# A change to a kernel

A Trainium2 kernel in Tile for eight cores. Each change is traced through the code before it is run; then its result is given, and at the end why.

## The inputs

From the reference program:

~~~python
kernel_name = 'mk_sandwich_d1_jaxref_r8_baf5f8'
~~~

The reference program's inputs, by name, type and shape, before any split over the cores:

~~~text
L0_attn_x: bfloat16 [4, 1024, 128]
L0_attn_w_qkv: bfloat16 [384, 128]
L0_attn_w_out: bfloat16 [128, 128]
L0_attn_sorf_signs: bfloat16 [16, 4, 3, 64]
L0_attn_sorf_scales: bfloat16 [16, 4, 64]
L0_ffn_gate_w: bfloat16 [8, 128]
L0_ffn_gate_b: bfloat16 [8]
L0_ffn_w1: bfloat16 [8, 128, 512]
L0_ffn_b1: bfloat16 [8, 512]
L0_ffn_w2: bfloat16 [8, 512, 128]
L0_ffn_b2: bfloat16 [8, 128]
~~~

## The kernel

This version passes the check below.

~~~python
import numpy as np
import ml_dtypes
import concourse.bass as bass
import concourse.tile as tile
from concourse import mybir
from concourse.libnrt import (
    PhysicalAddress,
    get_dma_mask_from_physical,
    logical_to_physical_core_id,
)
F32 = mybir.dt.float32
BF16 = mybir.dt.bfloat16
ACT = mybir.ActivationFunctionType
OP = mybir.AluOpType
AX = mybir.AxisListType
POOL = mybir.EngineType.Pool
NT = 512
NJ = 4
NH = 16
HD = 8
NM = 32
NE = 8
def input_shard_spec():
    return {"L0_attn_x": (("core_a", "core_b"), "hbm", None)}
def _hadamard(n):
    h = np.array([[1.0]])
    while h.shape[0] < n:
        h = np.block([[h, h], [h, -h]])
    return h
def _consts():
    packs = []
    for group in (_const_a(), _const_b()):
        cols, parts, off = {}, [], 0
        for name, arr in group:
            full = np.zeros((128, arr.shape[1]), np.float32)
            full[: arr.shape[0]] = arr
            cols[name] = (off, arr.shape[1], arr.shape[0])
            off += arr.shape[1]
            parts.append(full)
        packs.append((cols, np.concatenate(parts, axis=1).astype(ml_dtypes.bfloat16)))
    return packs
def _const_a():
    return [("ident", np.eye(128)), ("center", np.eye(128) - 1.0 / 128)]
def _const_b():
    h64 = _hadamard(64)
    e16 = np.zeros((NH, 128))
    e16[np.arange(128) // HD, np.arange(128)] = 1.0
    hmask = np.zeros((128, NH))
    hmask[np.arange(128), np.arange(128) // HD] = 1.0
    smask = np.zeros((128, 4, 9))
    for p in range(128):
        smask[p, p // NM, :] = 1.0
    return [
        ("e16", e16),
        ("h64", h64),
        ("h8rep", np.tile(h64[:, :HD], (1, NH))),
        ("hmask", hmask),
        ("hmaskS", hmask / 4096.0),
        ("smask", np.tile(smask.reshape(128, 36), (1, 4))),
    ]
def _rope():
    freqs = 10000.0 ** (-np.arange(0, HD, 2, dtype=np.float64) / HD)
    out = np.zeros((2, 128, 2, NT), np.float32)
    j, p = np.meshgrid(np.arange(NJ), np.arange(128), indexing="ij")
    sign = np.where(np.arange(128) % 2 == 0, -1.0, 1.0)[:, None]
    for half in range(2):
        pos = np.maximum(half * NT + 4 * p.ravel() + j.ravel() - 1, 0)
        d = np.arange(128) % HD
        ang = freqs[d // 2][:, None] * pos[None, :]
        out[half, :, 0] = np.cos(ang)
        out[half, :, 1] = sign * np.sin(ang)
    return out.reshape(2, 128, 2 * NT).astype(ml_dtypes.bfloat16)
def _route(arm, rank):
    base = arm.logical - arm.logical % 8
    src = arm.pa.phys
    dst = logical_to_physical_core_id(base + rank, arm.node_id_4, trn_type="TRN2")
    pa = PhysicalAddress.from_phys(dst)
    return pa.pnc, pa.rid, get_dma_mask_from_physical(src, dst)
STAGES = (
    [(e, 0, 2) for e in range(8)]
    + [(e, 2, 2) for e in range(6)]
    + [(6, 2, 1), (7, 2, 1), (6, 3, 1), (7, 3, 1)]
)
def kernel(tc, ins, outs):
    nc = tc.nc
    x_d = ins["L0_attn_x"]
    out_d = outs[0]
    (colsA, packA), (colsB, packB) = _consts()
    packA_d = nc.inline_tensor(packA, name="cpacka")
    packB_d = nc.inline_tensor(packB, name="cpackb")
    rope_d = nc.inline_tensor(_rope(), name="ropetab")
    zrow_d = nc.inline_tensor(np.zeros((1, NE * 512), ml_dtypes.bfloat16), name="zrow")
    with (
        tc.sbuf_pool(name="w", bufs=1) as wp,
        tc.sbuf_pool(name="s", bufs=1) as sp,
        tc.sbuf_pool(name="h", bufs=8) as hp,
        tc.psum_pool(name="ps", bufs=8) as pp,
        tc.manual_schedule(
            engines={POOL, mybir.EngineType.PE, mybir.EngineType.Activation, mybir.EngineType.DVE}
        ),
    ):
        def sb(shape, dt, name):
            return sp.tile(shape, dt, name=name)
        def ps(shape, dt=F32, name="b"):
            return pp.tile(shape, dt, name=name, tag="b")
        srx = wp.tile([128, 2, 144], BF16, name="srx")
        gbuf = wp.tile([128, 8, 256], BF16, name="gbuf")
        grow = [wp.tile([64, 8, 256], BF16, name=f"grow{j}") for j in range(2)]
        with tc.collective(
            replica_groups=[list(range(8))], shared_outs=[srx[:], gbuf[:], grow[0][:], grow[1][:]], sems=4
        ) as cc:
            wkv = wp.tile([128, 2, 128], BF16, name="wkv")
            nc.scalar.dma_start(
                out=wkv[:], in_=ins["L0_attn_w_qkv"][128:384, :].rearrange("(t o) e -> o t e", t=2)
            )
            cstA = wp.tile([128, packA.shape[1]], BF16, name="cstA")
            nc.sync.dma_start(out=cstA[:], in_=packA_d[:, :])
            x_sb = wp.tile([128, NJ, 128], BF16, name="x_sb")
            nc.sync.dma_start(
                out=x_sb[:],
                in_=x_d.rearrange("c l e -> (c l) e").rearrange("(p j) e -> p j e", j=NJ),
            )
            sg = wp.tile([NH, 192], BF16, name="sg")
            nc.scalar.dma_start(
                out=sg[:],
                in_=ins["L0_attn_sorf_signs"][:, 0, :, :].rearrange("h k p -> h (k p)"),
            )
            cstB = wp.tile([128, packB.shape[1]], BF16, name="cstB")
            nc.scalar.dma_start(out=cstB[:], in_=packB_d[:, :])
            gx = wp.tile([128, NM], BF16, name="gx")
            nc.gpsimd.dma_start(
                out=gx[:],
                in_=ins["L0_attn_sorf_scales"][:, 0:1, 0:NM].broadcast_to([NH, HD, NM]),
            )
            s1b = wp.tile([128, 1], BF16, name="s1b")
            nc.gpsimd.dma_start(
                out=s1b[:], in_=ins["L0_attn_sorf_signs"][:, 0, 0:1, 0:HD].rearrange("h o d -> h d o")
            )
            half = nc.sync.partition_id() % 2
            rope = wp.tile([128, 2, NT], BF16, name="rope")
            nc.sync.dma_start(
                out=rope[:].rearrange("p a t -> p (a t)"),
                in_=rope_d[bass.ds(half, 1), :, :].rearrange("o p t -> (o p) t"),
            )
            wq = wp.tile([128, 128], BF16, name="wq")
            nc.sync.dma_start(out=wq[:], in_=ins["L0_attn_w_qkv"][0:128, :])
            wo = wp.tile([128, 128], BF16, name="wo")
            nc.sync.dma_start(out=wo[:], in_=ins["L0_attn_w_out"][:, :])
            gw = wp.tile([NE, 128], BF16, name="gw")
            nc.sync.dma_start(out=gw[:], in_=ins["L0_ffn_gate_w"][:, :])
            gbc = wp.tile([NE, 1], BF16, name="gbc")
            nc.sync.dma_start(out=gbc[:], in_=ins["L0_ffn_gate_b"].rearrange("(e o) -> e o", o=1))
            b2r = wp.tile([128, 256], BF16, name="b2r")
            nc.gpsimd.memset(b2r[:], 0.0)
            for i in range(2):
                nc.sync.dma_start(
                    out=b2r[NE * i : NE * i + NE, 128 * i : 128 * i + 128], in_=ins["L0_ffn_b2"][:, :]
                )
            wl = wp.tile([128, NE, 512], BF16, name="wl")
            w1 = [wp.tile([128, 2, 512], BF16, name=f"w1_{i}") for i in range(4)]
            w2 = [wp.tile([128, 2, 4, 128], BF16, name=f"w2_{i}") for i in range(4)]
            for i in range(4):
                e2 = slice(2 * i, 2 * i + 2)
                nc.sync.dma_start(
                    out=w1[i][0:127], in_=ins["L0_ffn_w1"][e2, 0:127, :].rearrange("e d h -> d e h")
                )
                nc.sync.dma_start(out=w1[i][127:128], in_=ins["L0_ffn_b1"][e2, :].unsqueeze(0))
                if i == 0:
                    nc.sync.dma_start(
                        out=wl[127:128], in_=zrow_d[:, :].rearrange("o (e h) -> o e h", e=NE)
                    )
                if i % 2 == 0:
                    e4 = slice(2 * i, 2 * i + 4)
                    nc.sync.dma_start(
                        out=wl[0:127, e4, :],
                        in_=ins["L0_ffn_w1"][e4, 127:128, :].rearrange("e o h -> o e h").broadcast_to([127, 4, 512]),
                    )
            def fold(e, engine):
                w = w1[e // 2][:, e % 2, :]
                engine.tensor_tensor(w, w, wl[:, e, :], op=OP.subtract)
            def C(name):
                tile_, cols = (cstA, colsA) if name in colsA else (cstB, colsB)
                o, n, r = cols[name]
                return tile_[0:r, o : o + n]
            ident = C("ident")
            zero = sb([128, NT], BF16, "zero")
            nc.vector.memset(zero[:], 0.0)
            def spin(n):
                pz = ps([128, NT])
                for _ in range(n):
                    nc.tensor.matmul(pz[:], lhsT=zero[:, 0:128], rhs=zero[:], start=True, stop=True)
            spin(6)
            eps = sb([128, 1], F32, "eps")
            nc.gpsimd.memset(eps[:], 1e-5)
            nc.scalar.preload_act_table_set("natural_log_exp_and_others")
            mhalf = sb([128, NJ], F32, "mhalf")
            nc.gpsimd.memset(mhalf[:], -0.5)
            identf = sb([128, 128], F32, "identf")
            nc.gpsimd.tensor_copy(identf[:], ident)
            def inv_sqrt(out, var, **bias):
                nc.scalar.activation(out, var, ACT.Ln, **bias)
                nc.scalar.activation(out, out, ACT.Exp, scale=-0.5)
            def rstd(var, n, name):
                ve = sb([128, n], F32, name + "_ve")
                nc.vector.tensor_scalar(ve[:], var, 1e-5, None, op0=OP.add)
                r = sb([128, n], F32, name)
                nc.gpsimd.tensor_tensor(r[:], ve[:], mhalf[:, 0:n], op=OP.pow)
                return r
            pt = ps([128, 2, 128], BF16)
            for t in range(2):
                nc.tensor.transpose(pt[:, t, :], wkv[:, t, :], ident)
            wT = sb([128, 2, 128], BF16, "wT")
            nc.scalar.copy(wT[:], pt[:])
            px = ps([128, NJ, 128], BF16)
            for j in range(NJ):
                nc.tensor.transpose(px[:, j, :], x_sb[:, j, :], ident)
            def swapped(out, w):
                wp_ = w.rearrange("p (i two) -> p i two", two=2)
                op_ = out.rearrange("p (i two) -> p i two", two=2)
                for two in range(2):
                    nc.tensor.matmul(
                        op_[:, :, two], lhsT=C("center"), rhs=wp_[:, :, 1 - two], start=True, stop=True
                    )
            psg = ps([64, 2, 128])
            for t in range(2):
                nc.tensor.matmul(
                    psg[:, t, :], lhsT=sg[:, 64 * (t + 1) : 64 * (t + 2)], rhs=C("e16"), start=True, stop=True
                )
            pc = ps([128, 256])
            nc.tensor.matmul(
                pc[:], lhsT=C("center"), rhs=wT[:].rearrange("p t o -> p (t o)"), start=True, stop=True
            )
            psw = ps([128, 128])
            swapped(psw[:], wT[:, 0, :])
            st = sb([128, NJ, 6], F32, "st")
            mv = sb([128, NJ, 2], F32, "mv")
            for j in range(NJ):
                nc.vector.bn_stats(st[:, j, :], x_sb[:, j, :])
            xT = sb([128, NJ, 128], BF16, "xT")
            nc.scalar.copy(xT[:], px[:])
            for j in range(NJ):
                nc.vector.bn_aggr(mv[:, j, :], st[:, j, :])
            wch = sb([128, 256], BF16, "wch")
            nc.scalar.copy(wch[:], pc[:])
            wsw = sb([128, 128], BF16, "wsw")
            nc.scalar.copy(wsw[:], psw[:])
            xTf = xT[:].rearrange("p j t -> p (j t)")
            r1 = sb([128, NJ], F32, "r1")
            inv_sqrt(r1[:], mv[:, :, 1], bias=eps[:])
            a1 = sb([64, 128], BF16, "a1")
            nc.vector.tensor_tensor(a1[:], psg[:, 0, :], C("h8rep"), op=OP.mult)
            s3x = sb([64, 128], F32, "s3x")
            nc.vector.tensor_copy(s3x[:], psg[:, 1, :])
            vxe = sb([128, NJ], F32, "vxe")
            gs = sb([128, NM], BF16, "gs")
            nc.gpsimd.tensor_tensor(gs[:], gx[:], s1b[:].broadcast_to([128, NM]), op=OP.mult)
            gm = sb([128, NH, NM], BF16, "gm")
            nc.gpsimd.tensor_tensor(
                gm[:],
                C("hmaskS").unsqueeze(2).broadcast_to([128, NH, NM]),
                gs[:].unsqueeze(1).broadcast_to([128, NH, NM]),
                op=OP.mult,
            )
            dg = sb([128, NJ, 128], BF16, "dg")
            nc.gpsimd.tensor_tensor(
                dg[:],
                ident.unsqueeze(1).broadcast_to([128, NJ, 128]),
                r1[:].unsqueeze(2).broadcast_to([128, NJ, 128]),
                op=OP.mult,
            )
            def rotate(out, src, h):
                c = slice(256 * h, 256 * h + 256)
                nc.vector.tensor_tensor(out[:], src[:], rope[:, :, c], op=OP.mult)
            pb = ps([64, 128])
            nc.tensor.matmul(pb[:], lhsT=C("h64"), rhs=a1[:], start=True, stop=True)
            wcl = sb([128, 256], BF16, "wcl")
            nc.vector.tensor_tensor(wcl[:], pc[:], wch[:], op=OP.subtract)
            a2 = sb([64, 128], BF16, "a2")
            nc.vector.tensor_tensor(a2[:], pb[:], s3x[:], op=OP.mult)
            pk_ = [ps([128, 2, 256]) for _ in range(2)]
            kt = [sb([128, 2, 256], BF16, f"kt{h}") for h in range(2)]
            for h in range(2):
                c = slice(256 * h, 256 * h + 256)
                nc.tensor.matmul(pk_[h][:, 0, :], lhsT=wch[:, 0:128], rhs=xTf[:, c], start=True, stop=True)
                nc.tensor.matmul(pk_[h][:, 1, :], lhsT=wsw[:], rhs=xTf[:, c], start=True, stop=True)
            ptq = ps([128, 128], BF16)
            nc.tensor.transpose(ptq[:], wq[:], ident)
            wqT = sb([128, 128], BF16, "wqT")
            nc.scalar.copy(wqT[:], ptq[:])
            pcm = ps([128, NH, NM])
            nc.tensor.matmul(
                pcm[:], lhsT=a2[:], rhs=C("h64")[:, 0:NM].unsqueeze(1).broadcast_to([64, NH, NM]), start=True, stop=True
            )
            rotate(kt[0], pk_[0], 0)
            wbd = sb([128, NH, NM], BF16, "wbd")
            nc.vector.tensor_tensor(wbd[:], pcm[:], gm[:], op=OP.mult)
            wbdf = wbd[:].rearrange("p h m -> p (h m)")
            pkv = [ps([128, 2, 256]) for _ in range(2)]
            ksq = sb([128, NJ, 128], F32, "ksq")
            for jj in range(2):
                for n, ww in enumerate((wch, wcl)):
                    for i in range(2):
                        nc.tensor.matmul(
                            pkv[jj][:, i, :], lhsT=xT[:, 2 * jj + i, :], rhs=ww[:],
                            start=(n == 0 and i == 0), stop=(n == 1 and i == 1),
                        )
                for i in range(2):
                    j = 2 * jj + i
                    nc.scalar.activation(
                        ksq[:, j, :], pkv[jj][:, i, 0:128], ACT.Square, scale=r1[:, j : j + 1]
                    )
            pqw = ps([128, 2, 128])
            wqh = sb([128, 2, 128], BF16, "wqh")
            nc.gpsimd.tensor_scalar(vxe[:], mv[:, :, 1], 1e-5, None, op0=OP.add)
            xc = sb([128, NJ, 128], F32, "xc")
            nc.gpsimd.tensor_tensor(
                xc[:], x_sb[:], mv[:, :, 0:1].broadcast_to([128, NJ, 128]), op=OP.subtract
            )
            kphi = sb([128, NJ, NT], BF16, "kphi")
            nraw = sb([128, NJ, NH], F32, "nraw")
            enk = sb([128, NJ, NH], F32, "enk")
            wv = sb([128, NJ, NH], F32, "wv")
            vext = sb([128, NJ, NH, 9], F32, "vext")
            vhi = sb([128, NJ, 144], BF16, "vhi")
            vlo = sb([128, NJ, 144], BF16, "vlo")
            vf = vext[:].rearrange("p j h c -> p j (h c)")
            def norm_sum(jj):
                sl = slice(2 * jj, 2 * jj + 2)
                nc.vector.tensor_reduce(
                    nraw[:, sl, :],
                    ksq[:, sl, :].rearrange("p j (h d) -> p j h d", d=HD),
                    axis=AX.X,
                    op=OP.add,
                )
            def norm_exp(jj):
                sl = slice(2 * jj, 2 * jj + 2)
                nc.scalar.activation(enk[:, sl, :], nraw[:, sl, :], ACT.Exp, scale=-0.5)
                nc.gpsimd.tensor_copy(vext[:, sl, :, 8], enk[:, sl, :])
            def value_weight(jj):
                sl = slice(2 * jj, 2 * jj + 2)
                nc.vector.tensor_tensor(
                    wv[:, sl, :], enk[:, sl, :], r1[:, sl].unsqueeze(2).broadcast_to([128, 2, NH]), op=OP.mult
                )
            def value_half(jj):
                sl = slice(2 * jj, 2 * jj + 2)
                nc.vector.tensor_tensor(
                    vext[:, sl, :, 0:8],
                    pkv[jj][:, :, 128:256].rearrange("p j (h d) -> p j h d", d=HD),
                    wv[:, sl, :].unsqueeze(3).broadcast_to([128, 2, NH, HD]),
                    op=OP.mult,
                )
            def value_split(jj, engine):
                sl = slice(2 * jj, 2 * jj + 2)
                engine.tensor_copy(vhi[:, sl, :], vf[:, sl, :])
                engine.tensor_tensor(vlo[:, sl, :], vf[:, sl, :], vhi[:, sl, :], op=OP.subtract)
            def kfeat(j):
                pk = ps([128, NT])
                c = slice(128 * (j % 2), 128 * (j % 2) + 128)
                for n in range(2):
                    nc.tensor.matmul(
                        pk[:], lhsT=kt[j // 2][:, n, c], rhs=wbdf, start=(n == 0), stop=(n == 1)
                    )
                nc.scalar.activation(kphi[:, j, :], pk[:], ACT.Exp, scale=r1[:, j : j + 1])
            kfeat(0)
            rotate(kt[1], pk_[1], 1)
            norm_sum(0)
            norm_sum(1)
            norm_exp(0)
            norm_exp(1)
            kfeat(1)
            nc.tensor.matmul(pqw[:, 0, :], lhsT=C("center"), rhs=wqT[:], start=True, stop=True)
            swapped(pqw[:, 1, :], wqT[:])
            nc.vector.tensor_copy(wqh[:], pqw[:])
            pxn = ps([128, NJ, 128])
            for j in range(NJ):
                nc.tensor.matmul(pxn[:, j, :], lhsT=x_sb[:, j, :], rhs=dg[:, j, :], start=True, stop=True)
            value_weight(0)
            value_weight(1)
            value_half(0)
            value_split(0, nc.gpsimd)
            value_half(1)
            value_split(1, nc.vector)
            xnT = sb([128, NT], BF16, "xnT")
            def xn_copy(h):
                nc.scalar.copy(
                    xnT[:, 256 * h : 256 * h + 256], pxn[:, 2 * h : 2 * h + 2, :].rearrange("p j t -> p (j t)")
                )
            xn_copy(0)
            kfeat(2)
            kfeat(3)
            xn_copy(1)
            pwo = ps([128, 128])
            nc.tensor.matmul(pwo[:], lhsT=wo[:], rhs=C("center"), start=True, stop=True)
            woT = sb([128, 128], F32, "woT")
            pq, qt, qsq = [], [], []
            def q_rows(h):
                pq.append(ps([128, 2, 256]))
                qt.append(sb([128, 2, 256], BF16, f"qt{h}"))
                qsq.append(sb([128, 256], BF16, f"qsq{h}"))
                for n in range(2):
                    nc.tensor.matmul(
                        pq[h][:, n, :], lhsT=wqh[:, n, :], rhs=xnT[:, 256 * h : 256 * h + 256], start=True, stop=True
                    )
            q_rows(0)
            pS = ps([128, 4, 36])
            order = [(0, 0), (1, 0), (2, 0), (0, 1), (1, 1), (2, 1), (3, 0), (3, 1)]
            for j, n in order:
                for hb in range(4):
                    nc.tensor.matmul(
                        pS[:, hb, :],
                        lhsT=kphi[:, j, hb * 128 : (hb + 1) * 128],
                        rhs=(vhi, vlo)[n][:, j, hb * 36 : (hb + 1) * 36],
                        start=((j, n) == order[0] and hb == 0),
                        stop=((j, n) == order[-1] and hb == 3),
                    )
            rotate(qt[0], pq[0], 0)
            nc.scalar.activation(qsq[0][:], pq[0][:, 0, :], ACT.Square)
            sme = sb([128, 2, 144], BF16, "sme")
            sloc = sb([128, 144], F32, "sloc")
            pSf = pS[:].rearrange("p a b -> p (a b)")
            nc.vector.tensor_tensor(sme[:, 0, :], pSf, C("smask"), op=OP.mult)
            nc.vector.tensor_tensor(sloc[:], pSf, C("smask"), op=OP.mult)
            nc.vector.tensor_tensor(sme[:, 1, :], sloc[:], sme[:, 0, :], op=OP.subtract)
            fold(0, nc.gpsimd)
            for arm in tc.SwitchCoreId([POOL], n=128):
                pid_, rid_, mask_ = _route(arm, (arm.logical % 8) ^ 1)
                cc.remote_dma(
                    srx[:], sme[:], remote_sem=cc.sems[0], pid=pid_, routing_id=rid_, dma_engine_mask=mask_
                )
                cc.wait_inc(cc.sems[0], bin(mask_).count("1"), acquire=[srx[:]])
            H = range(2)
            qphi = sb([128, 4, NT], BF16, "qphi")
            po = [None, None]
            def qfeat(h, g):
                c = slice(256 * h, 256 * h + 256)
                pk = ps([128, 2, 256])
                for q in range(2):
                    hb = 2 * g + q
                    for n in range(2):
                        nc.tensor.matmul(
                            pk[:, q, :], lhsT=wbdf[:, hb * 128 : (hb + 1) * 128], rhs=qt[h][:, n, :],
                            start=(q == 0 and n == 0), stop=(q == 1 and n == 1),
                        )
                nc.scalar.activation(qphi[:, 2 * g : 2 * g + 2, c], pk[:], ACT.Exp)
            def omat(h, src, blocks=range(4)):
                for hb in blocks:
                    for i in range(2):
                        j = 2 * h + i
                        for n in range(2):
                            po_started.setdefault(h, 0)
                            po_started[h] += 1
                            nc.tensor.matmul(
                                po[h][:, i, hb * 4 : hb * 4 + 4, :],
                                lhsT=qphi[:, hb, j * 128 : (j + 1) * 128],
                                rhs=src[:, n, hb * 36 : (hb + 1) * 36],
                                start=po_started[h] == 1,
                                stop=po_started[h] == 32,
                            )
            po_started = {}
            gwf = sb([NE, 128], F32, "gwf")
            nc.gpsimd.tensor_tensor(
                gwf[:], gw[:], gw[:, 127:128].broadcast_to([NE, 128]), op=OP.subtract
            )
            nc.gpsimd.tensor_copy(gwf[:, 127:128], gbc[:])
            gws = sb([NE, 2, 128], BF16, "gws")
            nc.gpsimd.tensor_copy(gws[:, 0, :], gwf[:])
            nc.gpsimd.tensor_tensor(gws[:, 1, :], gwf[:], gws[:, 0, :], op=OP.subtract)
            eq = sb([128, NJ, NH], F32, "eq")
            def qnorm_mm(h):
                pn[h] = ps([128, 2, NH])
                for i in range(2):
                    nc.tensor.matmul(
                        pn[h][:, i, :], lhsT=qsq[h][:, i * 128 : (i + 1) * 128], rhs=C("hmask"), start=True, stop=True
                    )
            def qnorm(h):
                nc.vector.tensor_scalar(
                    eq[:, 2 * h : 2 * h + 2, :], pn[h][:], 174.0, 2.0 * float(np.log(32e-6)), op0=OP.min, op1=OP.add
                )
                nc.scalar.activation(eq[:, 2 * h : 2 * h + 2, :], eq[:, 2 * h : 2 * h + 2, :], ACT.Exp, scale=0.5)
            def w2_load(ii):
                for i in ii:
                    nc.gpsimd.memset(w2[i][:, 0, 0, 0:1], 0.0)
                    nc.sync.dma_start(
                        out=w2[i][:],
                        in_=ins["L0_ffn_w2"][2 * i : 2 * i + 2].rearrange("e (p b) o -> p e b o", b=4),
                    )
            pn = [None, None]
            qfeat(0, 0)
            qfeat(0, 1)
            qnorm_mm(0)
            qnorm(0)
            q_rows(1)
            rotate(qt[1], pq[1], 1)
            nc.scalar.activation(qsq[1][:], pq[1][:, 0, :], ACT.Square)
            po[0] = ps([128, 2, NH, 9])
            omat(0, sme, (0, 1))
            omat(0, sme, (2, 3))
            omat(0, srx)
            qfeat(1, 0)
            nc.scalar.copy(woT[:], pwo[:])
            qfeat(1, 1)
            qnorm_mm(1)
            pgw = ps([128, 2, NE], BF16)
            for n in range(2):
                nc.tensor.transpose(pgw[:, n, :], gws[:, n, :], ident[0:NE, 0:NE])
            gwT = sb([128, 2, NE], BF16, "gwT")
            fold(4, nc.vector)
            nhi = sb([128, NT], BF16, "nhi")
            x1 = [None, sb([128, 2, 128], F32, "x1_1")]
            x1c = [sb([128, 2, 128], F32, f"x1c_{h}") for h in H]
            x1p = sb([128, 2, 128], F32, "x1p")
            gate = [sb([128, 2, NE], F32, f"gate{h}") for h in H]
            acc = [sb([128, 2, 128], F32, f"acc{h}") for h in H]
            nlo = [sb([128, 256], BF16, f"nlo{h}") for h in H]
            n1t = [sb([128, 2, 128], F32, f"n1_{h}") for h in H]
            n1 = [[n1t[h][:, i, :] for i in range(2)] for h in H]
            nc.gpsimd.memset(n1t[1][:, :, 127:128], 1.0)
            x1l = sb([128, 2], F32, "x1l")
            zr = sb([128, 2], F32, "zr")
            w2_load((0, 1, 2, 3))
            for e in range(1, 4):
                fold(e, nc.gpsimd)
            osb = [sb([128, 2, 128], F32, f"osb{h}") for h in H]
            rec = [sb([128, 2, NH], F32, f"rec{h}") for h in H]
            oT = [sb([128, 2, 128], F32, f"oT{h}") for h in H]
            lg = [sb([128, 2, NE], F32, f"lg{h}") for h in H]
            ex = [sb([128, 2, NE], F32, f"ex{h}") for h in H]
            zs = [sb([128, 2], F32, f"zs{h}") for h in H]
            pnt, pat, pot, plg = {}, {}, {}, {}
            m2, ra, m3, r3 = {}, {}, {}, {}
            def stats(src, name):
                s_ = sb([128, 2, 6], F32, name + "_s")
                m_ = sb([128, 2, 2], F32, name + "_m")
                for i in range(2):
                    nc.vector.bn_stats(s_[:, i, :], src[:, i, :])
                for i in range(2):
                    nc.vector.bn_aggr(m_[:, i, :], s_[:, i, :])
                return m_
            def heads_a(h):
                nc.vector.tensor_tensor(
                    rec[h][:], po[h][:, :, :, 8], eq[:, 2 * h : 2 * h + 2, :], op=OP.max
                )
            def heads_b(h):
                nc.vector.reciprocal(rec[h][:], rec[h][:])
            def heads_o(h):
                nc.vector.tensor_tensor(
                    osb[h][:].rearrange("p j (h d) -> p j h d", d=HD),
                    po[h][:, :, :, 0:8],
                    rec[h][:].unsqueeze(3).broadcast_to([128, 2, NH, HD]),
                    op=OP.mult,
                )
            def heads_t(h):
                pot[h] = ps([128, 2, 128])
                for i in range(2):
                    nc.tensor.transpose(pot[h][:, i, :], osb[h][:, i, :], identf[:])
            def heads_c(h):
                nc.scalar.copy(oT[h][:], pot[h][:])
            pa1 = []
            def project_out(h):
                if h == 0:
                    pat[h] = [ps([128, 128])[:] for _ in range(2)]
                else:
                    pa = ps([128, 2, 128])
                    pa1.append(pa)
                    pat[h] = [pa[:, i, :] for i in range(2)]
                for i in range(2):
                    nc.tensor.matmul(pat[h][i], lhsT=oT[h][:, i, :], rhs=woT[:], start=True, stop=True)
            def attn_copy(h):
                at = sb([128, 2, 128], F32, f"at{h}")
                nc.vector.tensor_copy(at[:], pa1[0][:])
                pat[h] = [at[:, i, :] for i in range(2)]
            va = {}
            cov = [sb([128, 2], F32, f"cov{h}") for h in H]
            ln1s = [sb([128, 2, 6], F32, f"ln1s{h}") for h in H]
            ccj = sb([128, 2, 128], F32, "ccj")
            def ln1_bn(h, i):
                nc.vector.bn_stats(ln1s[h][:, i, :], pat[h][i])
            lnv = {}
            def ln1_sq():
                va[0] = sb([128, 2], F32, "va0")[:]
                sqj = sb([128, 2, 128], F32, "sqj")
                ra[0] = sb([128, 2], F32, "ra0")
                for i in range(2):
                    nc.scalar.activation(
                        sqj[:, i, :], pat[0][i], ACT.Square, scale=float(128.0**-0.5), accum_out=va[0][:, i : i + 1]
                    )
                inv_sqrt(ra[0][:], va[0], bias=eps[:])
            def ln1_aggr(h):
                m2[h] = sb([128, 2, 2], F32, f"m2_{h}")
                for i in range(2):
                    nc.vector.bn_aggr(m2[h][:, i, :], ln1s[h][:, i, :])
                va[h] = m2[h][:, :, 1]
            def ln1(h):
                lnv[h] = sb([128, 2], F32, f"ve{h}")
                ra[h] = sb([128, 2], F32, f"ra{h}")
                nc.vector.tensor_scalar(lnv[h][:], va[h], 1e-5, None, op0=OP.add)
                nc.gpsimd.tensor_tensor(ra[h][:], lnv[h][:], mhalf[:, 0:2], op=OP.pow)
            def ln1_cov(h, cols=range(2)):
                for i in cols:
                    nc.vector.tensor_tensor_reduce(
                        out=ccj[:, i, :], in0=pat[h][i], in1=xc[:, 2 * h + i, :], scale=1.0 / 64, scalar=0.0,
                        op0=OP.mult, op1=OP.add, accum_out=cov[h][:, i : i + 1],
                    )
            def ln2_w(h):
                w = sb([128, 2], F32, f"w{h}")
                for v, add in ((va[h], cov[h][:]), (w[:], vxe[:, 2 * h : 2 * h + 2])):
                    for i in range(2):
                        nc.vector.scalar_tensor_tensor(
                            w[:, i : i + 1], v[:, i : i + 1], ra[h][:, i : i + 1], add[:, i : i + 1],
                            op0=OP.mult, op1=OP.add,
                        )
                r3[h] = sb([128, 2], F32, f"r3{h}")
                if h == 0:
                    nc.scalar.activation(r3[h][:], w[:], ACT.Ln)
                    nc.scalar.activation(n1t[0][:, :, 127], r3[h][:], ACT.Exp, scale=0.5)
                    nc.scalar.activation(r3[h][:], r3[h][:], ACT.Exp, scale=-0.5)
                else:
                    nc.gpsimd.tensor_tensor(r3[h][:], w[:], mhalf[:, 0:2], op=OP.pow)
            def ln2_x(h, i, cols=None):
                if h == 1:
                    out, cols = x1[1][:, i, :], slice(0, 128)
                elif cols is None:
                    cols = slice(0, 127)
                    out = n1[0][i][:, cols]
                else:
                    out = x1l[:, i : i + 1]
                nc.vector.scalar_tensor_tensor(
                    out, pat[h][i][:, cols], ra[h][:, i : i + 1], xc[:, 2 * h + i, cols],
                    op0=OP.mult, op1=OP.add,
                )
            def normed(h):
                for i in range(2):
                    nc.vector.tensor_scalar(
                        n1[h][i][:, 0:127], x1[h][:, i, 0:127], r3[h][:, i : i + 1], None, op0=OP.mult
                    )
            def rows64(cols):
                return cols.rearrange("p (b i q) -> p i b q", b=2, i=2)
            def normed_t(h):
                pnt[h] = []
                for k in range(2):
                    if h == 0 or k == 0:
                        pt_ = ps([128, 256])
                    pv = pt_[:, 128 * k : 128 * k + 128]
                    nc.tensor.transpose(pv, n1[h][k], identf[:])
                    pnt[h].append(pv)
                    if h == 0:
                        (nc.scalar.copy, nc.vector.tensor_copy)[k](nhi[:, 128 * k : 128 * k + 128], pv)
                if h == 1:
                    pnt[1] = [pt_[:].rearrange("p (i b q) -> p i b q", i=2, b=2)]
                    nc.scalar.copy(rows64(nhi[:, 256:512]), pnt[1][0])
            def residual(h, blocks=()):
                if h == 0:
                    nc.gpsimd.tensor_tensor(
                        x1c[0][:, :, 0:127], n1t[0][:, :, 0:127], mv[:, 0:2, 0:1].broadcast_to([128, 2, 127]), op=OP.add
                    )
                    nc.gpsimd.tensor_tensor(x1c[0][:, :, 127], x1l[:], mv[:, 0:2, 0], op=OP.add)
                    return
                for b, i in blocks:
                    p = slice(64 * b, 64 * b + 64)
                    dst = x1p if i == b else x1c[1]
                    nc.gpsimd.tensor_tensor(
                        dst[p, i, :], x1[1][p, i, :], mv[p, 2 + i, 0:1].broadcast_to([64, 128]), op=OP.add
                    )
                    if i != b:
                        nc.sync.dma_start(out=x1p[64 * i : 64 * i + 64, b, :], in_=x1c[1][p, i, :])
            def nlo_sub(h):
                if h == 1:
                    nc.vector.tensor_tensor(
                        rows64(nlo[1][:]), pnt[1][0], rows64(nhi[:, 256:512]), op=OP.subtract
                    )
                    return
                for k in range(2):
                    c = slice(128 * k, 128 * k + 128)
                    nc.vector.tensor_tensor(nlo[0][:, c], pnt[0][k], nhi[:, c], op=OP.subtract)
            def logits(h):
                plg[h] = ps([128, 2, 2, NE])
                for i in range(2):
                    c = slice(i * 128, (i + 1) * 128)
                    for n, src in enumerate((nhi[:, 256 * h : 256 * h + 256], nlo[h])):
                        nc.tensor.matmul(
                            plg[h][:, i], lhsT=src[:, c], rhs=gwT[:],
                            start=(i == 0 and n == 0), stop=(i == 1 and n == 1),
                        )
            mx = [sb([128, 2, 8], F32, f"mx{h}") for h in H]
            def top2(h, step=None):
                if step in (None, 0):
                    nc.vector.tensor_copy(lg[h][:], plg[h][:, :, 0, :])
                if step in (None, 1):
                    nc.vector.tensor_tensor(lg[h][:], lg[h][:], plg[h][:, :, 1, :], op=OP.add)
                if step in (None, 2):
                    for i in range(2):
                        nc.vector.max(mx[h][:, i, :], lg[h][:, i, :])
                if step in (None, 3):
                    if h == 1:
                        nc.vector.tensor_tensor(
                            ex[h][:], lg[h][:], mx[h][:, :, 0:1].broadcast_to([128, 2, NE]), op=OP.subtract
                        )
                    else:
                        for i in range(2):
                            nc.vector.scalar_tensor_tensor(
                                ex[h][:, i, :], lg[h][:, i, :], mx[h][:, i, 0:1],
                                r3[h][:, i : i + 1].broadcast_to([128, NE]), op0=OP.subtract, op1=OP.mult,
                            )
                    nc.vector.tensor_tensor(
                        gate[h][:], lg[h][:], mx[h][:, :, 1:2].broadcast_to([128, 2, NE]), op=OP.is_ge
                    )
            def gate_exp(h):
                nc.scalar.activation(ex[h][:], ex[h][:], ACT.Exp)
            def gates(h):
                nc.vector.tensor_reduce(zs[h][:], ex[h][:], axis=AX.X, op=OP.add)
                nc.vector.tensor_tensor(gate[h][:], gate[h][:], ex[h][:], op=OP.mult)
                nc.vector.reciprocal(zs[h][:], zs[h][:])
                g16 = gb16[h][:, 0 : 2 * NE].rearrange("p (i e) -> p i e", e=NE)
                if h == 0:
                    nc.vector.tensor_tensor(zr[:], zs[0][:], r3[0][:], op=OP.mult)
                    nc.vector.tensor_tensor(
                        g16, gate[0][:], zs[0][:].unsqueeze(2).broadcast_to([128, 2, NE]), op=OP.mult
                    )
                scale = zr if h == 0 else zs[h]
                nc.vector.tensor_tensor(
                    gate[h][:], gate[h][:], scale[:].unsqueeze(2).broadcast_to([128, 2, NE]), op=OP.mult
                )
                if h == 1:
                    nc.vector.tensor_copy(g16, gate[h][:])
            pgt, gT, py0 = {}, {}, {}
            gb16 = [sb([128, 128], BF16, f"gateb{h}") for h in H]
            for h in H:
                nc.gpsimd.memset(gb16[h][:], 0.0)
            def bias_a(h):
                pgt[h] = ps([128, 128], BF16)
                nc.tensor.transpose(pgt[h][:], gb16[h][:], ident)
                gT[h] = sb([128, 128], BF16, f"gT{h}")
                nc.vector.tensor_copy(gT[h][:], pgt[h][:])
            def bias_mm(h):
                py0[h] = ps([128, 2, 128])
                nc.tensor.matmul(
                    py0[h][:].rearrange("p i o -> p (i o)"), lhsT=gT[h][:], rhs=b2r[:], start=True, stop=True
                )
            def bias_add(h, dst):
                nc.vector.tensor_tensor(dst[:], dst[:], py0[h][:], op=OP.add)
            def l1_mm(e, j0, nj):
                w1v = w1[e // 2][:, e % 2, :].rearrange("d (p b) -> d b p", b=4)
                n = nj * 128
                per = NT // n
                phs = []
                for g in range(4 // per):
                    ph = ps([128, per, n])
                    for q in range(per):
                        nc.tensor.matmul(
                            ph[:, q, :], lhsT=w1v[:, g * per + q, :], rhs=nhi[:, j0 * 128 : j0 * 128 + n],
                            start=True, stop=True,
                        )
                    phs.append(ph)
                return phs
            def l1_cols(e, k):
                w1v = w1[e // 2][:, e % 2, :].rearrange("d (p b) -> d b p", b=4)
                ph = ps([128, 4, 128])
                for b in range(4):
                    nc.tensor.matmul(
                        ph[:, b, :], lhsT=w1v[:, b, :], rhs=nhi[:, 128 * k : 128 * k + 128], start=True, stop=True
                    )
                return ph
            def l1_ht(e, j0, nj):
                return hp.tile([128, 4, nj * 128], BF16, name="ht", tag=f"ht{nj}", bufs=4)
            def l1_ev(e, nj, phs, ht, g, engine):
                per = NT // (nj * 128)
                dst = ht[:, g * per : (g + 1) * per, :]
                if engine is nc.scalar:
                    nc.scalar.activation(dst, phs[g][:], ACT.Relu)
                else:
                    nc.vector.tensor_scalar(dst, phs[g][:], 0.0, None, op0=OP.max)
            def layer2(e, j0, nj, ht, only=None):
                cols = range(nj) if only is None else [only]
                py = ps([128, len(cols), 128])
                for n, i in enumerate(cols):
                    for b in range(4):
                        nc.tensor.matmul(
                            py[:, n, :],
                            lhsT=ht[:, b, i * 128 : (i + 1) * 128],
                            rhs=w2[e // 2][:, e % 2, b, :],
                            start=(b == 0),
                            stop=(b == 3),
                        )
                return py
            def combine(e, j0, nj, py, shared):
                h, k = j0 // 2, j0 % 2
                if shared or e == 0:
                    dst = acc[h] if e == 0 else hp.tile([128, 2, 128], F32, name="tmp", tag="tmp", bufs=3)
                    nc.vector.tensor_tensor(
                        dst[:], py[:], gate[h][:, :, e : e + 1].broadcast_to([128, 2, 128]), op=OP.mult
                    )
                    if h in py0 and e:
                        bias_add(h, dst)
                        del py0[h]
                    if e:
                        nc.gpsimd.tensor_tensor(acc[h][:], acc[h][:], dst[:], op=OP.add)
                    return
                for i in range(nj):
                    nc.vector.scalar_tensor_tensor(
                        acc[h][:, k + i, :], py[:, i, :], gate[h][:, k + i, e : e + 1], acc[h][:, k + i, :],
                        op0=OP.mult, op1=OP.add,
                    )
            orow = out_d.rearrange("c l e -> (c l e)")
            m4, r4 = {}, {}
            xo = sb([128, 2, 128], BF16, "xo")
            xor = [sb([128, 128], BF16, f"xor{i}") for i in range(2)]
            ln3s = [sb([128, 6], F32, f"ln3s{i}") for i in range(2)]
            ln3m = [sb([128, 2], F32, f"ln3m{i}") for i in range(2)]
            ln3r = [sb([128, 1], F32, f"ln3r{i}") for i in range(2)]
            def row_stats(i):
                nc.vector.bn_stats(ln3s[i][:], acc[1][:, i, :])
            def row_aggr(i):
                nc.vector.bn_aggr(ln3m[i][:], ln3s[i][:])
                inv_sqrt(ln3r[i][:], ln3m[i][:, 1:2], bias=eps[:])
            def row_center(i):
                nc.vector.tensor_scalar(acc[1][:, i, :], acc[1][:, i, :], ln3m[i][:, 0:1], None, op0=OP.subtract)
            def row_norm(i):
                nc.vector.scalar_tensor_tensor(
                    xor[i][:], acc[1][:, i, :], ln3r[i][:], x1p[:, i, :], op0=OP.mult, op1=OP.add
                )
            def final_stats(h):
                m4[h] = stats(acc[h], f"ln3_{h}")
                r4[h] = sb([128, 2], F32, f"r4{h}")
            def final_center(h):
                nc.gpsimd.tensor_tensor(
                    acc[h][:], acc[h][:], m4[h][:, :, 0:1].broadcast_to([128, 2, 128]), op=OP.subtract
                )
            def final_norm(h):
                engine = nc.gpsimd
                engine.tensor_tensor(
                    acc[h][:], acc[h][:], r4[h][:].unsqueeze(2).broadcast_to([128, 2, 128]), op=OP.mult
                )
                engine.tensor_tensor(xo[:], acc[h][:], x1c[h][:], op=OP.add)
            def final_send(parts):
                for arm in tc.SwitchCoreId([POOL, mybir.EngineType.SP], n=128):
                    me = arm.logical % 8
                    pid_, rid_, mask_ = _route(arm, 0)
                    for sem, moves, dst, out in parts:
                        for to, row in moves:
                            cc.remote_dma(
                                to(me), row, remote_sem=cc.sems[sem], pid=pid_, routing_id=rid_, dma_engine_mask=mask_
                            )
                    if me == 0:
                        tot = 0
                        base = arm.logical - me
                        d0 = arm.pa.phys
                        for r in range(8):
                            s = logical_to_physical_core_id(base + r, arm.node_id_4, trn_type="TRN2")
                            tot += bin(get_dma_mask_from_physical(s, d0)).count("1")
                        for sem, moves, dst, out in parts:
                            cc.wait_inc(cc.sems[sem], tot * len(moves), acquire=[dst[:]])
                            nc.sync.dma_start(out=out, in_=dst[:])
            def half_part():
                return (
                    1,
                    [(lambda me: gbuf[:, me, :], xo[:].rearrange("p j e -> p (j e)"))],
                    gbuf,
                    orow.rearrange("(r p h f) -> h p r f", r=8, h=2, f=256)[0],
                )
            def row_part(i):
                return (
                    2 + i,
                    [
                        (lambda me, u=u: grow[i][:, me, 128 * u : 128 * u + 128], xor[i][64 * u : 64 * u + 64, :])
                        for u in range(2)
                    ],
                    grow[i],
                    orow.rearrange("(r b q h f) -> h b q r f", r=8, b=2, h=2, f=256)[1, i],
                )
            N = len(STAGES)
            hts, phs = [None] * N, [None] * N
            def first(s):
                if phs[s] is None:
                    phs[s] = l1_mm(*STAGES[s])
                    hts[s] = l1_ht(*STAGES[s])
            def evac(s, engines):
                for g, engine in enumerate(engines):
                    l1_ev(STAGES[s][0], STAGES[s][2], phs[s], hts[s], g, engine)
                    if s == 12 and g == 0:
                        inv_sqrt(r4[0][:], m4[0][:, :, 1], bias=eps[:])
            A, V = nc.scalar, nc.vector
            heads_a(0)
            heads_b(0)
            heads_o(0)
            heads_t(0)
            heads_c(0)
            qnorm(1)
            nc.scalar.copy(gwT[:], pgw[:])
            for e in range(5, NE):
                fold(e, nc.vector)
            po[1] = ps([128, 2, NH, 9])
            omat(1, sme, (0, 1))
            omat(1, srx, (0, 1))
            omat(1, sme, (2, 3))
            omat(1, srx, (2, 3))
            project_out(0)
            heads_a(1)
            heads_b(1)
            spin(4)
            ln1_sq()
            heads_o(1)
            ln1_cov(0, [0])
            ln1_cov(0, [1])
            heads_t(1)
            heads_c(1)
            ln2_w(0)
            spin(2)
            ln2_x(0, 0)
            ln2_x(0, 1)
            for i in range(2):
                ln2_x(0, i, slice(127, 128))
            normed_t(0)
            project_out(1)
            for e in range(2):
                hts[e] = l1_ht(*STAGES[e])
            halves = [(k, e, l1_cols(e, k)) for k in range(2) for e in range(2)]
            for k, e, ph in sorted(halves, key=lambda v: (v[1], v[0])):
                nc.scalar.activation(hts[e][:, :, 128 * k : 128 * k + 128], ph[:], ACT.Relu)
            nlo_sub(0)
            attn_copy(1)
            logits(0)
            first(2)
            ln1_bn(1, 0)
            top2(0, 0)
            ln1_bn(1, 1)
            top2(0, 1)
            ln1_aggr(1)
            top2(0, 2)
            ln1(1)
            top2(0, 3)
            gate_exp(0)
            evac(2, (A, A))
            ln1_cov(1)
            gates(0)
            ahead = 2
            SPLIT = N - 5
            for s in range(N):
                if s != SPLIT:
                    py = layer2(*STAGES[s], hts[s])
                if s == SPLIT - 1:
                    py_split = layer2(*STAGES[SPLIT], hts[SPLIT], only=0)
                if s == 4:
                    normed_t(1)
                if s == 5:
                    bias_mm(0)
                if s == 6:
                    logits(1)
                    top2(1)
                new = list(range(ahead + 1, min(s + 4 if s < 11 else 2 * s - 6, N)))
                for t in new:
                    first(t)
                ahead = max([ahead] + new)
                if s == 9:
                    bias_a(1)
                if s != SPLIT:
                    combine(*STAGES[s], py, s < 8)
                if s == SPLIT - 1:
                    combine(STAGES[SPLIT][0], 2, 1, py_split, False)
                if s == SPLIT + 1:
                    combine(STAGES[SPLIT][0], 3, 1, layer2(*STAGES[SPLIT], hts[SPLIT], only=1), False)
                for t in new:
                    if t >= N - 4:
                        evac(t, (A,))
                    else:
                        evac(t, (A, V if t in (5, 7, 9) else A))
                if s == 0:
                    ln2_w(1)
                    ln2_x(1, 0)
                    ln2_x(1, 1)
                    residual(0)
                if s == 1:
                    normed(1)
                if s == 3:
                    residual(1, ((0, 1), (1, 0)))
                    bias_a(0)
                if s == 4:
                    nlo_sub(1)
                if s == 6:
                    gate_exp(1)
                if s == 7:
                    gates(1)
                if s == 8:
                    final_stats(0)
                    final_center(0)
                if s == 9:
                    final_norm(0)
                if s == 10:
                    bias_mm(1)
                    for i in range(2):
                        nc.vector.tensor_tensor(
                            acc[1][:, i, :], acc[1][:, i, :], py0[1][:, i, :], op=OP.add
                        )
                if s == 11:
                    final_send([half_part()])
                    residual(1, ((0, 0), (1, 1)))
                if s == N - 2:
                    row_stats(0)
            row_aggr(0)
            row_stats(1)
            row_center(0)
            row_aggr(1)
            row_norm(0)
            row_center(1)
            row_norm(1)
            final_send([row_part(0), row_part(1)])
~~~

## The check

Each version is built for the chip and then run in the instruction-level simulator with its race detector on. The run must end, and the outputs must be finite and agree with the reference within bounds. A version can fail by a data race, a semaphore race, a deadlock, NaN or inf, wrong values, a read of memory that it has not written, or a refusal by the build. The simulator fills memory that was never written with NaN and refuses most reads of bytes that still belong to an earlier tile. Tile gives a tile its slot at its first write; tiles of one tag take their slots in the order in which the code first writes them, while other ready work may be reordered; a deadlock over slots is found when the kernel is built.

## Change 1, to the kernel above

~~~diff
--- before.py
+++ after.py
@@ -811,7 +811,12 @@
                 nc.vector.bn_stats(ln3s[i][:], acc[1][:, i, :])
             def row_aggr(i):
                 nc.vector.bn_aggr(ln3m[i][:], ln3s[i][:])
-                inv_sqrt(ln3r[i][:], ln3m[i][:, 1:2], bias=eps[:])
+                if i == 0:
+                    nc.gpsimd.tensor_scalar(
+                        ln3r[0][:], ln3m[0][:, 1:2], 1e-5, -0.5, op0=OP.add, op1=OP.pow
+                    )
+                else:
+                    inv_sqrt(ln3r[1][:], ln3m[1][:, 1:2], bias=eps[:])
             def row_center(i):
                 nc.vector.tensor_scalar(acc[1][:, i, :], acc[1][:, i, :], ln3m[i][:, 0:1], None, op0=OP.subtract)
             def row_norm(i):
~~~

### Trace

1. The diff has one hunk, in `row_aggr`. For `i == 0`, the two ScalarE activations of `inv_sqrt` (Ln with bias `eps`, then Exp with scale -0.5) become one GpSimd `tensor_scalar`. It reads `ln3m[0][:, 1:2]`, F32 [128,1], and writes `ln3r[0][:]`, F32 [128,1], with immediates 1e-5 and -0.5 and ops add then pow. For `i == 1` the old call stays with the index written out. No PSUM bank, semaphore, pool tag or tile is added.

2. Arithmetic. The old form gives exp(-0.5 * ln(var + eps)), with `eps` memset to 1e-5. The new form gives (var + 1e-5) ** -0.5. Are the operands in the right order for pow? `rstd` and `ln1` compute base = first operand and exponent = `mhalf`, which is -0.5, through `op=OP.pow`. In `tensor_scalar` the stream value is likewise the left operand: `row_center` subtracts a scalar from the stream with op0=subtract, and no reverse is asked for. The base is at least 1e-5 because a variance from `bn_aggr` is nonnegative, up to rounding. No NaN arises, and both forms are the same function.

3. Column choice. `bn_aggr` writes mean in column 0 and variance in column 1. `row_center` uses `ln3m[i][:, 0:1]` as mean, and the old call used `1:2` as variance. The new call keeps `1:2`, and partition count and free size match the output.

4. Engine legality. Both operands are SBUF tiles from `sb`, so the Trainium skill's rule that GpSimd cannot touch PSUM is kept. Does GpSimd take `tensor_scalar` with immediates? `nc.gpsimd.tensor_scalar(vxe[:], mv[:, :, 1], 1e-5, None, op0=OP.add)` already does so with one op. Does it take pow? `nc.gpsimd.tensor_tensor(ra[h][:], lnv[h][:], mhalf[:, 0:2], op=OP.pow)` does so as a tensor-tensor op. The combination of two ops with pow as op1 and an immediate exponent is not printed elsewhere on this engine. The Trainium skill does not say whether pow is allowed there. Each part is legal separately; the combination leaves a small residual risk of refusal. The dtypes are F32 throughout, so no low-precision output is involved.

5. Who writes the bytes first? The tail runs `row_stats(0)` at s = N-2 = 16, where N = 8 + 6 + 4 = 18. That comes after `combine` of stage 16, (7,2,1), the last writer of `acc[1][:, 0, :]`. Stage 17 is (7,3,1) and updates column 1 only. `row_aggr(0)` then writes `ln3m[0]` on VectorE, and the GpSimd op reads it. This is a cross-engine read after write that Tile sees through the tile access and covers with a semaphore.

6. Who reads `ln3r[0]`? `row_norm(0)` on VectorE passes `ln3r[i][:]` as a [128,1] scalar. Its producer was ScalarE and is now Pool; the dependency is again tracked by tile. Does `row_center(0)` conflict? It reads `ln3m[0][:, 0:1]` and writes `acc[1][:, 0, :]`, while Pool only reads `ln3m[0]`, so two readers share it. `ln3r[0]` and `ln3r[1]` are separate tiles, so the ScalarE writes for i = 1 do not meet the Pool write.

7. Pool queue order. Pool is in `manual_schedule`, so the printed order stands. Before the new op come `final_send([half_part()])` at s = 11 with core 0's `wait_inc` on `cc.sems[1]`, then `residual(1, ((0, 0), (1, 1)))`. After it comes `final_send([row_part(0), row_part(1)])`. Can the new op close a cycle? Core 0 waits for `xo` from eight ranks, and every rank sends it before reaching its own new op; those sends need `final_norm(0)`, placed at s = 9. The new op waits for VectorE `bn_aggr` of row 0, which needs stage 16 results. On core 0 this may sit behind the earlier remote wait, but no peer needs core 0's row part to send its half.

8. VectorE order is bn_aggr 0, bn_stats 1, center 0, bn_aggr 1, norm 0, center 1, norm 1. Norm 0 waits for Pool, and Pool waits only for bn_aggr 0, which is earlier. The final sends come after the new op and wait for `xor`. No cycle forms.

9. ScalarE loses two activations for i = 0. No other ScalarE instruction used their result, and i = 1 reads `ln3m[1]`, not `ln3m[0]`. The table preload for Ln and Exp still serves row 1. Shared-port contention between Pool and VectorE described by the Trainium skill affects time, not values.

10. Weighing: ordering, shapes, first writes and numerics all close. The riskiest new access is the Pool read of `ln3m[0][:, 1:2]`, closed by the tracked `nc.vector.bn_aggr(ln3m[i][:], ln3s[i][:])`. The only leftover doubt is a builder refusal of add and pow in one Pool `tensor_scalar`, which nothing printed supports. The forecast is a pass.

Verdict before the run: it passes the check (chance of passing: 87 in 100).

### Result

The version was refused by the build.

~~~text
AssertionError: tensor_scalar on nc.gpsimd: op0=add and op1=pow must each be one of bypass, add, subtract, mult, max, min, is_equal, is_gt, is_ge, is_le, is_lt, the Pool engine's TENSOR_SCALAR op set (neuron-cc: NCC_IXCG966 "Instruction engine check failed (Pool)"; a bit-vector op pair is a Vector-engine-only form there, NCC_IBIR766). not_equal and the bit-vector ops run on nc.vector.tensor_scalar; divide, pow, mod and abs_max on neither engine's tensor_scalar
~~~

## Trying a fix

Step 4 of the trace already left this open as a residual risk: add with pow in one Pool tensor_scalar. The message settles it. op0=add is on the listed set and op1=pow is not, and pow is on neither engine's tensor_scalar, so moving the call to nc.vector is no cure. The repair keeps the add and gives pow to Pool's tensor_tensor with mhalf, as ln1 does.

~~~diff
--- before.py
+++ after.py
@@ -814,6 +814,7 @@
                 if i == 0:
                     nc.gpsimd.tensor_scalar(
-                        ln3r[0][:], ln3m[0][:, 1:2], 1e-5, -0.5, op0=OP.add, op1=OP.pow
-                    )
+                        ln3r[0][:], ln3m[0][:, 1:2], 1e-5, None, op0=OP.add
+                    )
+                    nc.gpsimd.tensor_tensor(ln3r[0][:], ln3r[0][:], mhalf[:, 0:1], op=OP.pow)
                 else:
                     inv_sqrt(ln3r[1][:], ln3m[1][:, 1:2], bias=eps[:])
~~~

The add has the form of the passing vxe call, and pow has the form of the ln1 call with an F32 mhalf column of -0.5. The new risk is the in-place read and write of ln3r[0] on Pool: both use all 128 partitions from partition 0, so each Q7 core rereads its own share, and Tile tracks the dependency. Pool order stays acyclic, since the pair waits only for bn_aggr of row 0. A pass is likely. Chance of passing: 93 in 100.

The patched version passed the check.

The pass confirms that add in Pool's `tensor_scalar` and pow in its `tensor_tensor` build and give agreeing values; the patched version was not run on a chip. The patch cures the fault for the check and keeps row 0 on Pool. It gives up the single fused call: Pool now runs two instructions. The forecast's "waits only for bn_aggr of row 0" leaves out `mhalf`, which an earlier Pool memset writes.

## Why change 1 failed

An operator is legal for one instruction on one engine, and the set for Pool's `tensor_scalar` comes from the build's own message. That set holds `add` but not `pow`, so `op1=OP.pow` was refused. Before the change row 0 went through `inv_sqrt`, Ln then Exp on ScalarE, so it asked Pool for no power. The operands, shapes and order of the added call play no part in the refusal.

On a chip. The build refuses this version, so no program exists and nothing reaches a chip.

The trace in hindsight. Step 4 saw the risk but weighed it wrongly. Its two quoted calls show `tensor_scalar` with `add` and `tensor_tensor` with `pow`, yet it concluded "Each part is legal separately". The pair never showed `pow` inside a `tensor_scalar`, so the doubtful part was `op1=OP.pow` itself, not the combination. The patched version, with the same two operators split over the two instructions, passed.

The printed code gave a warning: `rstd` and `ln1` do the add in a separate `tensor_scalar`, then use `tensor_tensor` with a tile memset to -0.5, although an immediate would have saved that tile. This is a hint, not proof; the operator list appears only in the message. Step 10 repeated the error by ranking the refusal as a leftover doubt "which nothing printed supports".

Step 7 spoke of core 0 sitting "behind the earlier remote wait", but `cc.wait_inc` by default only declares the count and holds no engine; this core's later uses of the acquired buffer wait for it. Step 5 miscounted the stages: (7,2,1) is stage 15, the last writer of `acc[1][:, 0, :]`, and stage 16 is (6,3,1), which updates column 1. So, against step 7, row 0's `bn_aggr` needs no data of stage 16, though in VectorE's fixed order it does come after that stage's `combine`. None of these slips bears on the refusal.

To carry over. When a change folds a Pool `tensor_tensor` power or a ScalarE Ln/Exp pair into a `tensor_scalar`, check each operator against that instruction's own set on that engine. `pow` in `tensor_tensor` is no evidence for `pow` in `tensor_scalar`.
